# Residual buffer of the last sequence, order of the first loads on the sync queue, and start order of the expert phase on the scalar engine

A Trainium2 kernel in raw Bass, reviewed for correctness before it was run.

## The reference

~~~python
import numpy as np
import jax
import jax.numpy as jnp
def _softmax(x, axis=-1):
    return jax.nn.softmax(x, axis=axis)
def _gelu(x):
    return jax.nn.gelu(x, approximate=True)
def _silu(x):
    return jax.nn.silu(x)
def _sigmoid(x):
    return jax.nn.sigmoid(x)
def _layernorm(x, axis=-1, eps=1e-05):
    m = jnp.mean(x, axis=axis, keepdims=True)
    v = jnp.var(x, axis=axis, keepdims=True)
    return (x - m) / jnp.sqrt(v + eps)
def _scatter_add(tgt, idx, src, axis=0):
    return tgt.at[idx].add(src)
def _segment_sum(src, seg, n):
    return jax.ops.segment_sum(src, seg, n)
kernel_name = 'mk_xattn_ffn_d1_seqx_r2_db2d44'
def setup_inputs(seed: int=0):
    np.random.seed(seed)
    _w = jnp.asarray
    def _rec_inputs():
        import jax
        import jax.numpy as jnp
        _rk = jax.random.key(seed)
        x = 7.22e-05 + 1 * jax.random.normal(jax.random.fold_in(_rk, 1), (32, 512, 512), jnp.float32)
        _lenS = 512 - jax.random.randint(jax.random.fold_in(_rk, 7), (32,), 0, max(1, 512 // 4) + 1, jnp.int32)
        _lenS2 = 512 - jax.random.randint(jax.random.fold_in(_rk, 8), (32,), 0, max(1, 512 // 4) + 1, jnp.int32)
        _ctx_1024P = jax.random.normal(jax.random.fold_in(_rk, 11), (32, 16, 512), jnp.float32)
        _ctx_1024c = jax.random.dirichlet(jax.random.fold_in(_rk, 511), 0.3 * jnp.ones((16,), jnp.float32), (32, 512))
        _ctx_1024t = jnp.einsum('bsk,bkd->bsd', _ctx_1024c, _ctx_1024P)
        _ctx_1024t = _ctx_1024t * jax.lax.rsqrt(jnp.mean(jnp.square(_ctx_1024t)) + 1e-12) * 0.953939
        ctx_1024 = 4.13588e-05 + 0.999923 * (_ctx_1024t + 0.3 * jax.random.normal(jax.random.fold_in(_rk, 611), (32, 512, 512), jnp.float32))
        return (x, ctx_1024)
    x, ctx_1024 = _rec_inputs()
    def _L0_xattn_setup():
        import jax, jax.numpy as jnp
        import numpy as np
        R = 3.9
        STRENGTH = 0.1
        N_ITER = 10
        I0 = 1.0
        OMEGA = 1.0
        KWAVE = 2.0
        ALPHA_BASE = 1.0
        LC = 0.5
        DE = 2.0
        CHIRP_N = 1
        AMIN = 0.1
        AMAX = 3.0
        FD = 1.5
        T = 0.0
        ATT_ALPHA = 1.5
        EPS = 1e-10
        FCI = 0.7
        STAB = 0.8
        DEMAND = 0.6
        BASE = 0.5
        SENS = 1.0
        DECAY = 0.1
        B, S, D4 = (4, 1024, 512)
        def hamilton(a, b):
            aw, ax, ay, az = jnp.split(a, 4, axis=-1)
            bw, bx, by, bz = jnp.split(b, 4, axis=-1)
            w = aw * bw - ax * bx - ay * by - az * bz
            x = aw * bx + ax * bw + ay * bz - az * by
            y = aw * by - ax * bz + ay * bw + az * bx
            z = aw * bz + ax * by - ay * bx + az * bw
            return jnp.concatenate([w, x, y, z], axis=-1)
        key = jax.random.key(seed)
        ks = jax.random.split(key, 8)
        sc = 0.02
        return {'query': jax.random.normal(ks[0], (B, S, D4), jnp.float32), 'memory': jax.random.normal(ks[1], (B, S, D4), jnp.float32), 'Wq': jax.random.normal(ks[2], (D4, D4), jnp.float32) * sc, 'bq': jnp.zeros((D4,), jnp.float32), 'Wk': jax.random.normal(ks[3], (D4, D4), jnp.float32) * sc, 'bk': jnp.zeros((D4,), jnp.float32), 'Wv': jax.random.normal(ks[4], (D4, D4), jnp.float32) * sc, 'bv': jnp.zeros((D4,), jnp.float32)}
    _L0_xattn_all = _L0_xattn_setup()
    _L0_xattn_in = {k: v for k, v in _L0_xattn_all.items() if k in ('Wq', 'bq', 'Wk', 'bk', 'Wv', 'bv')}
    del _L0_xattn_all
    def _L0_ffn_setup():
        import jax, jax.numpy as jnp
        import numpy as np
        B, L, H, E, I = (4, 1024, 512, 8, 2048)
        S = B * L
        CAP_FACTOR_EVAL = 2.0
        MIN_CAP = 4
        _cap = int(np.floor(CAP_FACTOR_EVAL * S / E))
        _cap += _cap % 2
        CAPACITY = max(_cap, MIN_CAP)
        def _layer_norm(x, g, b, eps=1e-05):
            mu = x.mean(-1, keepdims=True)
            var = ((x - mu) ** 2).mean(-1, keepdims=True)
            return (x - mu) * jax.lax.rsqrt(var + eps) * g + b
        key = jax.random.key(seed)
        ks = jax.random.split(key, 8)
        gate_std = float(np.sqrt(0.1 / H))
        return {'inputs': jax.random.normal(ks[0], (B, L, H), jnp.float32), 'gate_weight': jax.random.normal(ks[1], (E, H), jnp.float32) * gate_std, 'ln_gamma': jnp.ones((H,), jnp.float32), 'ln_beta': jnp.zeros((H,), jnp.float32), 'wi': jax.random.normal(ks[2], (E, H, I), jnp.float32) * float(1.0 / np.sqrt(H)), 'wo': jax.random.normal(ks[3], (E, I, H), jnp.float32) * float(1.0 / np.sqrt(I)), 'conf_w1': jax.random.normal(ks[4], (H // 2, H), jnp.float32) * float(np.sqrt(2.0 / (H + H // 2))), 'conf_b1': -jnp.ones((H // 2,), jnp.float32), 'conf_w2': jax.random.normal(ks[5], (1, H // 2), jnp.float32) * float(np.sqrt(2.0 / (1 + H // 2))), 'conf_b2': -jnp.ones((1,), jnp.float32), 'comp_w': jax.random.normal(ks[6], (1, H), jnp.float32) * float(1.0 / np.sqrt(H)), 'comp_b': jnp.zeros((1,), jnp.float32)}
    _L0_ffn_all = _L0_ffn_setup()
    _L0_ffn_in = {k: v for k, v in _L0_ffn_all.items() if k in ('gate_weight', 'ln_gamma', 'ln_beta', 'wi', 'wo', 'conf_w1', 'conf_b1', 'conf_w2', 'conf_b2', 'comp_w', 'comp_b')}
    del _L0_ffn_all
    return {'x': x, 'ctx_1024': ctx_1024, 'L0_xattn_Wq': _L0_xattn_in['Wq'], 'L0_xattn_bq': _L0_xattn_in['bq'], 'L0_xattn_Wk': _L0_xattn_in['Wk'], 'L0_xattn_bk': _L0_xattn_in['bk'], 'L0_xattn_Wv': _L0_xattn_in['Wv'], 'L0_xattn_bv': _L0_xattn_in['bv'], 'L0_ffn_gate_weight': _L0_ffn_in['gate_weight'], 'L0_ffn_ln_gamma': _L0_ffn_in['ln_gamma'], 'L0_ffn_ln_beta': _L0_ffn_in['ln_beta'], 'L0_ffn_wi': _L0_ffn_in['wi'], 'L0_ffn_wo': _L0_ffn_in['wo'], 'L0_ffn_conf_w1': _L0_ffn_in['conf_w1'], 'L0_ffn_conf_b1': _L0_ffn_in['conf_b1'], 'L0_ffn_conf_w2': _L0_ffn_in['conf_w2'], 'L0_ffn_conf_b2': _L0_ffn_in['conf_b2'], 'L0_ffn_comp_w': _L0_ffn_in['comp_w'], 'L0_ffn_comp_b': _L0_ffn_in['comp_b']}
def reference(x, ctx_1024, L0_xattn_Wq, L0_xattn_bq, L0_xattn_Wk, L0_xattn_bk, L0_xattn_Wv, L0_xattn_bv, L0_ffn_gate_weight, L0_ffn_ln_gamma, L0_ffn_ln_beta, L0_ffn_wi, L0_ffn_wo, L0_ffn_conf_w1, L0_ffn_conf_b1, L0_ffn_conf_w2, L0_ffn_conf_b2, L0_ffn_comp_w, L0_ffn_comp_b):
    import jax
    import jax.numpy as jnp
    def _L0_xattn_ref(query, memory, Wq, bq, Wk, bk, Wv, bv):
        import jax, jax.numpy as jnp
        import numpy as np
        R = 3.9
        STRENGTH = 0.1
        N_ITER = 10
        I0 = 1.0
        OMEGA = 1.0
        KWAVE = 2.0
        ALPHA_BASE = 1.0
        LC = 0.5
        DE = 2.0
        CHIRP_N = 1
        AMIN = 0.1
        AMAX = 3.0
        FD = 1.5
        T = 0.0
        ATT_ALPHA = 1.5
        EPS = 1e-10
        FCI = 0.7
        STAB = 0.8
        DEMAND = 0.6
        BASE = 0.5
        SENS = 1.0
        DECAY = 0.1
        B, S, D4 = (4, 1024, 512)
        def hamilton(a, b):
            aw, ax, ay, az = jnp.split(a, 4, axis=-1)
            bw, bx, by, bz = jnp.split(b, 4, axis=-1)
            w = aw * bw - ax * bx - ay * by - az * bz
            x = aw * bx + ax * bw + ay * bz - az * by
            y = aw * by - ax * bz + ay * bw + az * bx
            z = aw * bz + ax * by - ay * bx + az * bw
            return jnp.concatenate([w, x, y, z], axis=-1)
        s = jax.nn.sigmoid(jnp.linalg.norm(query, axis=-1))
        for _ in range(N_ITER):
            s = R * s * (1.0 - s)
        q = query * (1.0 + STRENGTH * (s[..., None] - 0.5))
        seq = q.shape[1]
        alpha = float(np.clip(ALPHA_BASE * (1.0 + LC * (FD - DE) / DE), AMIN, AMAX))
        beta = 2 * CHIRP_N + 1 - 2 * FD
        lam = jnp.arange(seq, dtype=q.dtype) / seq
        wave = I0 * jnp.sin(OMEGA * T + alpha * lam) * jnp.cos(OMEGA * T - KWAVE * lam + beta * lam ** 2)
        q = q * (1.0 + 0.1 * wave[None, :, None])
        dop = (1 - DECAY) * BASE + DECAY * jax.nn.sigmoid(jnp.float32(FCI * SENS))
        ser = (1 - DECAY) * BASE + DECAY * jax.nn.sigmoid(jnp.float32(STAB * SENS))
        nor = (1 - DECAY) * BASE + DECAY * jax.nn.sigmoid(jnp.float32(DEMAND * SENS))
        mem = memory * (0.4 * dop + 0.3 * ser + 0.3 * nor)
        Q = q @ Wq.T + bq
        K = mem @ Wk.T + bk
        V = mem @ Wv.T + bv
        Qf = jnp.fft.fft(Q, axis=-2)
        Kf = jnp.fft.fft(K, axis=-2)
        Vf = jnp.fft.fft(V, axis=-2)
        kidx = jnp.arange(seq, dtype=jnp.float32)
        filt = jnp.exp(1j * ATT_ALPHA * jnp.arctan(jnp.log(kidx + EPS)))[None, :, None]
        QK = hamilton(Qf * filt, Kf * filt)
        QKV = hamilton(QK, Vf * filt)
        attended = jnp.fft.ifft(QKV, axis=-2).real.astype(query.dtype)
        return attended
    def _L0_ffn_ref(inputs, gate_weight, ln_gamma, ln_beta, wi, wo, conf_w1, conf_b1, conf_w2, conf_b2, comp_w, comp_b):
        import jax, jax.numpy as jnp
        import numpy as np
        B, L, H, E, I = (4, 1024, 512, 8, 2048)
        S = B * L
        CAP_FACTOR_EVAL = 2.0
        MIN_CAP = 4
        _cap = int(np.floor(CAP_FACTOR_EVAL * S / E))
        _cap += _cap % 2
        CAPACITY = max(_cap, MIN_CAP)
        def _layer_norm(x, g, b, eps=1e-05):
            mu = x.mean(-1, keepdims=True)
            var = ((x - mu) ** 2).mean(-1, keepdims=True)
            return (x - mu) * jax.lax.rsqrt(var + eps) * g + b
        tokens = inputs.reshape(-1, H)
        residual = tokens
        tokens = _layer_norm(tokens, ln_gamma, ln_beta)
        complexity_score = jax.nn.sigmoid(tokens @ comp_w.T + comp_b).mean()
        hdn = jax.nn.relu(tokens @ conf_w1.T + conf_b1)
        confidence_score = jax.nn.sigmoid(hdn @ conf_w2.T + conf_b2).mean()
        logits = tokens.astype(jnp.float32) @ gate_weight.astype(jnp.float32).T
        probs = jax.nn.softmax(logits, axis=-1)
        top1 = jnp.argmax(logits, axis=-1)
        onehot = jax.nn.one_hot(top1, E, dtype=jnp.int32)
        rank_e = jnp.cumsum(onehot, axis=0) - onehot
        rank = jnp.sum(rank_e * onehot, axis=-1)
        keep = rank < CAPACITY
        weight = jnp.take_along_axis(probs, top1[:, None], axis=-1)[:, 0]
        weight = (weight * keep).astype(tokens.dtype)
        slot = jnp.where(keep, rank, 0)
        dispatch = jnp.zeros((E, CAPACITY, H), tokens.dtype)
        dispatch = dispatch.at[top1, slot].add(tokens * keep[:, None])
        h = jax.nn.gelu(jnp.einsum('ech,ehi->eci', dispatch, wi), approximate=False)
        expert_out = jnp.einsum('eci,eih->ech', h, wo)
        combined = weight[:, None] * expert_out[top1, slot]
        out = (residual + combined).reshape(inputs.shape)
        return out
    x = x + _L0_xattn_ref(_layernorm(x, axis=-1), ctx_1024, L0_xattn_Wq, L0_xattn_bq, L0_xattn_Wk, L0_xattn_bk, L0_xattn_Wv, L0_xattn_bv)
    x = x + _L0_ffn_ref(_layernorm(x, axis=-1), L0_ffn_gate_weight, L0_ffn_ln_gamma, L0_ffn_ln_beta, L0_ffn_wi, L0_ffn_wo, L0_ffn_conf_w1, L0_ffn_conf_b1, L0_ffn_conf_w2, L0_ffn_conf_b2, L0_ffn_comp_w, L0_ffn_comp_b)
    return x
_drawn_inputs = setup_inputs
def setup_inputs(seed=0):
    import zlib
    import numpy as np
    out = dict(_drawn_inputs(seed))
    spreads = {'L0_xattn_bq': (0.0, 0.1),
     'L0_xattn_bk': (0.0, 0.1),
     'L0_xattn_bv': (0.0, 0.1),
     'L0_ffn_ln_gamma': (1.0, 0.6),
     'L0_ffn_ln_beta': (0.0, 2.0),
     'L0_ffn_conf_b1': (-1.0, 0.2)}
    factors = {'L0_ffn_gate_weight': 30.773, 'L0_ffn_wi': 42.32, 'L0_ffn_wo': 34.922}
    for name, (base, spread) in spreads.items():
        noise = np.random.default_rng([zlib.crc32(name.encode()), seed]).standard_normal(out[name].shape)
        drawn = base * np.exp(spread * noise) if base else spread * noise
        out[name] = jnp.asarray(drawn.astype(out[name].dtype))
    for name, factor in factors.items():
        out[name] = (out[name] * factor).astype(out[name].dtype)
    return out
~~~

## The kernel before

This version passed the check below.

Parts that the change does not touch are left out, as marked.

~~~python
import concourse.bass as bass
import numpy as np
from concourse import mybir
from contextlib import ExitStack
P = 128
BATCH, SEQ, DIM = 32, 512, 512
ROWT = SEQ // P
CB = DIM // P
EXPERTS, INNER = 8, 2048
CAPACITY = 2 * (4 * 1024) // EXPERTS
SLOTS = EXPERTS * CAPACITY
META = 8
ROW = DIM + META
EPS = 1e-5
R_MAP, MAP_STEPS = 3.9, 10
SKIPPED = 1 << 20
GROUP = 512
GT = GROUP // P
ISTEPS = INNER // P
PAIRS = ISTEPS // 2
RING = 4
ROWS_AT = 5
# ... lines 23 to 56 left out
class Chain:
# ... lines 58 to 65 left out
    def wait(self, n=None):
        self.engine.wait_ge(self.sem, self.base + (self.n if n is None else n))
    def end(self):
        assert self.n == self.per, (self.n, self.per)
def wait(engine, sem, value):
    if not isinstance(value, int) or value > 0:
        engine.wait_ge(sem, value)
def xattn_moe_kernel(nc, x, ctx_in, wq, wk, wv, bq, bk, bv, gate, gamma, beta, wi, wo, out):
    f32, f32r, bf16 = mybir.dt.float32, mybir.dt.float32r, mybir.dt.bfloat16
    i32, u32 = mybir.dt.int32, mybir.dt.uint32
    ALU, ACT, AX = mybir.AluOpType, mybir.ActivationFunctionType, mybir.AxisListType
# ... lines 77 to 79 left out
    c_sgn = nc.inline_tensor(np.tile(np.repeat(quaternion_signs().reshape(1, 12), 8, 1), (16, 1)), "c_sgn").ap()
# ... lines 81 to 83 left out
    c_exp = nc.inline_tensor(np.tile(np.arange(EXPERTS, dtype=np.float32) - EXPERTS, (P, ROWT)), "c_exp").ap()
    bins_in = nc.dram_tensor("bins_in", [1, 6 * DIM], f32, kind="Internal").ap()
    bins_out = nc.dram_tensor("bins_out", [1, 2 * DIM], f32, kind="Internal").ap()
    slots = nc.dram_tensor("slots", [SLOTS, ROW], f32, kind="Internal").ap()
    outer = ExitStack()
    with outer:
        def sem(name):
            return outer.enter_context(nc.semaphore(name))
        eye = outer.enter_context(nc.sbuf_tensor("eye", [P, P], f32))
        gam, bet = (outer.enter_context(nc.sbuf_tensor(n, [P, CB], f32)) for n in ("gam", "bet"))
        w_raw = [outer.enter_context(nc.sbuf_tensor(f"w_raw{i}", [P, 2, 1024], f32)) for i in (0, 1)]
        raw_in = [sem(f"raw_in{i}") for i in (0, 1)]
        with ExitStack() as mem:
            def sb(name, shape, dt=f32):
                return mem.enter_context(nc.sbuf_tensor(name, shape, dt))
            def pb(name, shape):
                return mem.enter_context(nc.psum_tensor(name, shape, f32))
# ... lines 101 to 103 left out
            w_kh, w_kl, w_vh, w_vl = (sb(n, [P, CB, DIM], f32r) for n in ("w_kh", "w_kl", "w_vh", "w_vl"))
            c_high, c_low = (sb(n, [P, CB, 512], f32r) for n in ("c_high", "c_low"))
            pos = sb("pos", [P, ROWT])
            signs = sb("signs", [16, 3, 4, 8])
            tri, ones = sb("tri", [P, P], bf16), sb("ones", [P, P], bf16)
            token = sb("token", [P, ROWT])
            iota8 = sb("iota8", [P, ROWT, EXPERTS])
            gate_t = sb("gate_t", [P, CB, EXPERTS])
            gate_b = sb("gate_b", [P, CB, EXPERTS])
            gate_g = sb("gate_g", [P, CB, EXPERTS])
            gate_c = sb("gate_c", [P, EXPERTS])
            values = dict(minus_half=-0.5, half=0.5, minus_one=-1.0, zero=0.0, one=1.0, eps=EPS, dim=float(DIM), seq=float(SEQ),
                          inv_dim=1.0 / DIM, minus_inv_dim=-1.0 / DIM, inv_e=float(np.exp(-1.0)), r_map=R_MAP, strength=0.1, rest=1.0 - 0.1 * 0.5)
            const = {n: sb(n, [P, ROWT]) for n in values}
            bias16 = sb("bias16", [16, 3, 4, 8])
            running = sb("running", [P, EXPERTS])
            x_in, c_in = (w[:].rearrange("p a (b n) -> p (a b) n", n=DIM) for w in w_raw)
            x_res = sb("x_res", [P, ROWT, DIM])
            base = x_res
            q_rows = x_in
            q_fold, c_fold = (sb(n, [P, 2, 2, DIM]) for n in ("q_fold", "c_fold"))
            q_spec, c_spec = (sb(n, [P, CB, 512]) for n in ("q_spec", "c_spec"))
            re_buf = [sb(f"re{i}", [P, DIM]) for i in (0, 1)]
            s1, s2 = ([sb(f"{n}_{i}", [P, 2, 4, P]) for i in (0, 1)] for n in ("s1", "s2"))
            tri32, ones32 = s2[0][:, 0, 0], s2[0][:, 0, 1]
            prod = sb("prod", [P, 4, 2, DIM])
            kv_raw = prod[:].rearrange("p (w a) b n -> p w (a b) n", w=2)
            r_spec = sb("r_spec", [P, 2, 2, 4, P])
            real_row = sb("real_row", [1, 3, 2, DIM])
            real_in = sb("real_in", [16, 3, 2, 4, 8])
            real_t = sb("real_t", [16, 2, 4, 4, 8])
            real_u = sb("real_u", [16, 2, 4, 8])
            real_v = sb("real_v", [16, 2, 4, 8])
            real_p = sb("real_p", [16, 2, 4, 8])
            rows = sb("rows", [P, ROWT, ROW])
            x_tok = sb("x_tok", [P, ROWT, DIM])
            x_tok_t = [sb(f"x_tok_t{i}", [P, CB, P]) for i in (0, 1)]
            sum1, sum2, square1, square2, neg1, neg2 = (sb(n, [P, ROWT]) for n in ("sum1", "sum2", "square1", "square2", "neg1", "neg2"))
            unused = [[sb(f"unused{i}{j}", [P, DIM], bf16) for j in (0, 1)] for i in (0, 1)]
            st = [sb(f"st{i}", [P, ROWT]) for i in range(11)]
            q_scale, q_bias = sb("q_scale", [P, ROWT]), sb("q_bias", [P, ROWT])
# ... lines 145 to 155 left out
            xt_ps = [pb(f"xt_ps{i}", [P, 512]) for i in (0, 1)]
            even_ps, odd_ps = pb("even_ps", [P, 512]), pb("odd_ps", [P, 512])
            SETUP_DMAS = 15
            ZEROED = len(values) + 4
# ... lines 160 to 166 left out
            slots_clear = sem("slots_clear")
            x_loaded, c_loaded, res_loaded = sem("x_loaded"), sem("c_loaded"), sem("res_loaded")
            real_left, real_back = sem("real_left"), sem("real_back")
            real_loaded, real_stored = sem("real_loaded"), sem("real_stored")
            base_stored, scattered = sem("base_stored"), sem("scattered")
            sums1 = sem("sums1")
            stat1 = sem("stat1")
            q_ready = sem("q_ready")
            qf_ready, cf_ready = sem("qf_ready"), sem("cf_ready")
            f1_mm, f1_ev = sem("f1_mm"), sem("f1_ev")
            f2_mm, re_ready, conv = sem("f2_mm"), sem("re_ready"), sem("conv")
            ham = sem("ham")
# ... lines 179 to 181 left out
            g_mm, g_ev, logit_mm = sem("g_mm"), sem("g_ev"), sem("logit_mm")
            route, exp_done, rank_mm = sem("route"), sem("exp_done"), sem("rank_mm")
            real_step = sem("real_step")
            SUMS, STAT1, STAT2, CONV, HAM, UNF, ROUTE, REAL = 8, 46, 12, 24, 54, 8, 16, 27
            HAM_E, HAM_O = 27, 54
            PROJ = [(0, 0), (0, 1), (0, 2), (1, 0), (1, 1), (1, 2)]
            def seq(v, b):
                return v[bass.ds(b, 1), :, :].rearrange("a (t p) n -> p (a t) n", p=P)
            with nc.Block() as block:
                @block.sync
                def _(sp):
                    def load_x(b):
                        wait(sp, qf_ready, b * 2)
                        sp.dma_start(x_in, seq(x, b)).then_inc(x_loaded, 16)
                    def load_c(b):
                        wait(sp, cf_ready, b * 2)
                        sp.dma_start(c_in, seq(ctx_in, b)).then_inc(c_loaded, 16)
                    def batch(b, back, ahead):
                        if not back:
                            load_res(b)
                        if ahead:
                            load_c(b + 2)
                        sp.wait_ge(re_ready, b * 6 + 3)
                        sp.dma_start(bins_in, real_row[:].rearrange("o a s n -> o (a s n)")).then_inc(real_left, 16)
                        sp.wait_ge(real_left, b * 16 + 16)
                        sp.dma_start(real_in[:].rearrange("q a s c e -> q (a s c) e"),
                                     bins_in.rearrange("o (k q e) -> q (o k) e", q=16, e=8)).then_inc(real_loaded, 16)
                        if ahead:
                            load_x(b + 2)
                        sp.wait_ge(real_step, b * REAL + REAL)
                        sp.dma_start(bins_out.rearrange("o (k q e) -> q (o k) e", q=16, e=8),
                                     real_p[:].rearrange("q s c e -> q (s c) e")).then_inc(real_back, 16)
                        sp.wait_ge(ham, b * HAM + HAM_E)
                        sp.wait_ge(real_back, b * 16 + 16)
                        sp.dma_start(r_spec[0:1, 0].rearrange("o s c e -> o (s c e)"), bins_out).then_inc(real_stored, 16)
                        if back:
                            store(b - 1)
                            load_res(b)
                    def load_res(b):
                        wait(sp, base_stored, b * 16)
                        sp.dma_start(x_res[:], seq(x, b)).then_inc(res_loaded, 16)
                    def store(b):
                        sp.wait_ge(base_ready, b * 4 + 4)
                        sp.dma_start(seq(out, b), base[:]).then_inc(base_stored, 16)
                    load_x(0)
                    load_c(0)
                    sp.dma_start(fwd[:].rearrange("p a b c -> p (a b c)"), c_fwd).then_inc(fwd_in, 16)
                    sp.dma_start(pos[:], c_pos).then_inc(pos_in, 16)
                    for dst, src in ((signs[:].rearrange("p a b c -> p (a b c)"), c_sgn),
                                     (tri32, c_tri), (eye[:], c_eye), (token[:], c_tok),
                                     (iota8[:].rearrange("p t e -> p (t e)"), c_exp),
                                     (w_q[:], wq.rearrange("(k p) n -> p k n", p=P)),
                                     (kv_raw[:, 0], wk.rearrange("(k p) n -> p k n", p=P)),
                                     (kv_raw[:, 1], wv.rearrange("(k p) n -> p k n", p=P)),
                                     (inv[:].rearrange("p a b c -> p (a b c)"), c_inv),
                                     (gate_t[:], gate.rearrange("(k p) e -> p k e", p=P)),
                                     (gam[:], gamma),
                                     (bet[:], beta)):
                        sp.dma_start(dst, src).then_inc(consts_in, 16)
                    for a, v in enumerate((bq, bk, bv)):
                        sp.dma_start(bias16[:, a], v.rearrange("(c q e) -> q c e", c=4, q=16)).then_inc(consts_in, 16)
                    sp.wait_ge(setup_v, 1)
                    for t in range(ROWT):
                        sp.dma_start(slots.rearrange("(s t p) n -> p s t n", t=ROWT, p=P)[:, :, t, :],
                                     rows[:, 0:1, :].broadcast_to([P, SLOTS // (ROWT * P), ROW])
                                     ).then_inc(slots_clear, 16)
                    load_x(1)
                    load_c(1)
                    batch(0, False, True)
                    with sp.Fori(1, BATCH - 2) as b:
                        batch(b, True, True)
                    batch(BATCH - 2, True, False)
                    batch(BATCH - 1, True, False)
                    sp.wait_ge(qf_ready, BATCH * 2)
                    sp.wait_ge(cf_ready, BATCH * 2)
                    for k in range(2):
                        load_weights(sp, w_raw, raw_in, wi, wo, 0, k)
                    store(BATCH - 1)
                    sp.wait_ge(base_stored, 16 * BATCH)
                    sp.wait_ge(scattered, 64 * BATCH)
                @block.tensor
                def _(pe):
                    pe.wait_ge(fwd_in, 16)
                    def dft(b, folded, ready, first_unit):
                        pe.wait_ge(ready, b * 2 + 2)
                        for u in range(4):
                            if u < 2:
                                wait(pe, f1_ev, b * 8 + first_unit)
                            else:
                                pe.wait_ge(f1_ev, b * 8 + first_unit + u - 1)
                            ps = xt_ps[u % 2]
                            for eo in range(2):
                                for t in range(2):
                                    last = nc.tensor.matmul(ps[:, eo * 256:eo * 256 + 256],
                                                            folded[:, eo, t, u * P:(u + 1) * P], fwd[:, t, eo, :],
                                                            start=(t == 0), stop=(t == 1))
                            last.then_inc(f1_mm, 1)
                    def project(b, k, slots=(0, 1)):
                        tile, which = PROJ[k]
                        wh, wl = ((w_kh, w_kl), (w_vh, w_vl))[which - 1]
                        terms = ((q_spec, w_q),) if which == 0 else ((c_high, wh), (c_low, wh), (c_high, wl))
                        if k == 0 and 0 in slots:
                            pe.wait_ge(f1_ev, b * 8 + 8)
                        if k == 1:
# ... lines 286 to 288 left out
                        for s in slots:
                            for c in range(CB):
                                for n, (spec, w) in enumerate(terms):
                                    last = nc.tensor.matmul(pair[k % 2][:, s, :],
                                                            spec[:, c, tile * 256 + s * P:tile * 256 + (s + 1) * P],
                                                            w[:, c, :], start=(c == 0 and n == 0),
                                                            stop=(c == CB - 1 and n == len(terms) - 1))
                        if 1 in slots:
                            last.then_inc(f2_mm, 1)
                    def inverse(b, t):
                        if t == 0:
                            pe.wait_ge(ham, b * HAM + HAM_O)
                            pe.wait_ge(real_stored, b * 16 + 16)
                            wait(pe, route, b * ROUTE)
                        for tile, ps in ((0, even_ps), (1, odd_ps)):
                            if t:
                                pe.wait_ge(unfold, b * UNF + (2 if tile == 0 else 4))
                            for s in range(2):
                                last = nc.tensor.matmul(ps[:], inv[:, tile, s, t * P:(t + 1) * P],
# ... lines 308 to 349 left out
                    project(0, 2)
                    def batch(b, back, ahead):
                        project(b, 3)
                        if back:
# ... lines 354 to 361 left out
                        router(b - 1, b * 8 + (16 if ahead else 8), back, ahead)
                    def router(b, f1_done, back, ahead):
                        if ahead:
                            project(b + 2, 0, (0,))
# ... lines 366 to 391 left out
                def _(act):
# ... lines 393 to 417 left out
                    def sum_x2(b, t):
                        row_sum(b, t, rows, sum2, (unfold, b * UNF + UNF), (stat2, b * STAT2), sums2, unused[1])
                    def square_x2(b, t):
                        square_sum(b, t, rows, neg2, square2, (stat2, b * STAT2 + 1), sums2, unused[1])
                    def all_tiles(b, *steps):
                        for step in steps:
                            for t in range(ROWT):
                                step(b, t)
                    def q_of(b):
                        act.wait_ge(stat1, b * STAT1 + STAT1)
                        for t in range(ROWT):
                            nc.scalar.activation(q_rows[:, t, :], x_in[:, t, :], ACT.Identity, bias=q_bias[:, t:t + 1],
                                                 scale=q_scale[:, t:t + 1]).then_inc(q_ready, 1)
                    def spectra(b, spec, first_unit, free, between):
                        for u in range(4):
                            act.wait_ge(f1_mm, b * 8 + first_unit + u + 1)
                            if u == 0:
                                wait(act, *free)
# ... lines 436 to 442 left out
                    def real_parts(b, k):
                        tile, which = PROJ[k]
                        act.wait_ge(f2_mm, b * 6 + k + 1)
                        if k == 0:
                            wait(act, real_loaded, b * 16)
                        if tile == 0:
                            nc.scalar.activation(real_row[0:1, which], pair[k % 2][0:1, :, :], ACT.Copy)
                        wait(act, conv, b * CONV + (k - 1) * 4)
                        nc.scalar.activation(re_buf[k % 2][:], pair[k % 2][:, 0, :], ACT.Copy).then_inc(re_ready, 1)
                    def tokens(b):
                        act.wait_ge(stat2, b * STAT2 + STAT2)
                        wait(act, logit_mm, b * 4)
                        for t in range(ROWT):
                            nc.scalar.activation(x_tok[:, t, :], rows[:, t, 0:DIM], ACT.Identity,
                                                 bias=rows[:, t, DIM + 3:DIM + 4],
                                                 scale=rows[:, t, DIM + 2:DIM + 3]).then_inc(tok_ready, 1)
                    def base_of(b):
                        for t in range(ROWT):
                            nc.scalar.activation(base[:, t, :], rows[:, t, 0:DIM], ACT.Identity,
                                                 bias=rows[:, t, DIM + 5:DIM + 6],
                                                 scale=rows[:, t, DIM + 4:DIM + 5]).then_inc(base_ready, 1)
                    def token_blocks(b, tiles):
                        for t in tiles:
                            act.wait_ge(g_mm, b * 4 + t + 1)
                            if t < 2:
                                wait(act, logit_mm, b * 4)
                            else:
                                act.wait_ge(logit_mm, b * 4 + t - 1)
                            nc.scalar.activation(x_tok_t[t % 2][:].rearrange("p c e -> p (c e)"), xt_ps[t % 2][:],
                                                 ACT.Copy).then_inc(g_ev, 1)
                    def exps(b):
                        act.wait_ge(route, b * ROUTE + 3)
                        nc.scalar.activation(e_over[:], over[:], ACT.Exp).then_inc(exp_done, 1)
                    def spectra_c(b, *between):
                        spectra(b, c_spec, 0, (c_split, b * 2), between)
                    def spectra_q(b, *between):
                        spectra(b, q_spec, 4, (f2_mm, b * 6 - 2), between)
# ... lines 480 to 487 left out
                    real_parts(0, 1)
                    def batch(b, back, ahead, ahead2):
                        if ahead:
                            q_of(b + 1)
                        real_parts(b, 2)
                        real_parts(b, 3)
                        real_parts(b, 4)
                        of_x2 = [[(step, b - 1)] if back else [] for step in (sum_x2, square_x2)]
                        of_x = [[(step, b + 2)] if ahead2 else [] for step in (sum_x, square_x)]
                        if ahead:
                            spectra_c(b + 1, *of_x[0])
                        if back:
                            all_tiles(b - 1, sum_x2)
                        if ahead:
                            spectra_q(b + 1, *of_x2[1], *of_x[1])
                        else:
                            all_tiles(b - 1, square_x2)
                        real_parts(b, 5)
                        if back:
                            tokens(b - 1)
                            token_blocks(b - 1, (0, 1))
                        if ahead:
                            context_high(b + 1)
                            real_parts(b + 1, 0)
                        if back:
                            token_blocks(b - 1, (2, 3))
                            base_of(b - 1)
                        if ahead:
                            real_parts(b + 1, 1)
                        if back:
                            exps(b - 1)
                    batch(0, False, True, True)
# ... lines 520 to 529 left out
                def _(pool):
# ... lines 531 to 545 left out
                    def stats1(b):
# ... lines 547 to 555 left out
                        c.step(tv(n2, n2, k["dim"], ALU.mult)); c.wait()
                        c.step(tv(norm, n2, k["half"], ALU.pow)); c.wait()
                        c.step(tv(e, k["inv_e"], norm, ALU.pow)); c.wait()
                        c.step(tv(e, e, k["one"], ALU.add)); c.wait()
                        c.step(tv(s, e, k["minus_one"], ALU.pow)); c.wait()
# ... lines 561 to 621 left out
                    def scatter(b):
                        pool.wait_ge(route, b * ROUTE + ROUTE)
                        pool.wait_ge(base_ready, b * 4 + 4)
                        tv(token[:], token[:], k["seq"], ALU.add).then_inc(token_next, 1)
                        for t in range(ROWT):
                            nc.gpsimd.indirect_dma_start(
                                slots, bass.IndirectOffsetOnAxis(ap=slot_i[:, t:t + 1].bitcast(u32), axis=0),
                                rows[:, t, :], None, bounds_check=SLOTS - 1, oob_is_err=False).then_inc(scattered, 16)
                    def batch(b, product, router, ahead):
                        if product:
# ... lines 632 to 662 left out
                def _(dve):
# ... lines 664 to 666 left out
                    def fold(b, src, dst, ready, source, users):
                        dve.wait_ge(*source)
                        wait(dve, f1_mm, users)
                        for eo, op in ((0, ALU.add), (1, ALU.subtract)):
                            v.tensor_tensor(dst[:, eo], src[:, 0:2], src[:, 2:4], op).then_inc(ready, 1)
# ... lines 672 to 712 left out
                    def down(s, start):
                        out_ = []
                        for slot in range(2):
                            r = s[:, slot, start:start + 1, :]
                            out_.append(bass.AP(r.tensor, r.offset, [list(r.ap[0]), [-P, 2], [1, P]]))
                        return out_
                    def view(s, slot, first_, steps):
                        r = s[:, slot, first_:first_ + 1, :]
                        return bass.AP(r.tensor, r.offset, [list(r.ap[0]), [steps[0] * P, 2], [steps[1] * P, 2], [1, P]])
                    def hamilton(b, k, between=None):
                        products(b, k)
# ... lines 724 to 726 left out
                    def products(b, k):
                        l, r = s1[PROJ[k][0]], s2[PROJ[k][1] - 1]
                        dve.wait_ge(conv, b * CONV + (k + 1) * 4)
                        wait(dve, ham, hc.base + hc.n)
                        for m, (i, j) in enumerate(((0, 0), (1, 1), (0, 1), (1, 0))):
                            o = prod[:, m].rearrange("p w (h l e) -> p w h l e", h=2, l=2)
# ... lines 733 to 743 left out
                        hc.step(v.tensor_tensor(l[:, :, 0:4:3, :], parts[:, :, 0, 0:4:3], parts[:, :, 1, 0:4:3], ALU.subtract))
                    def back_to_parts(b, tile):
                        hc.wait()
                        r = r_spec[:, tile].rearrange("p s (h l) e -> p s h l e", h=2)
                        s = s1[tile]
                        d_c = down(s, 3)
                        both = bass.AP(d_c[0].tensor, d_c[0].offset, [list(d_c[0].ap[0]), [4 * P, 2], [-P, 2], [1, P]])
                        hc.step(v.tensor_tensor(r[:, :, :, 0], s[:, :, 0:2, :], both, ALU.add))
                        hc.step(v.tensor_tensor(r[:, 0, :, 1], s[:, 1, 0:2, :], d_c[1], ALU.subtract))
                        hc.step(v.tensor_tensor(r[:, 1, :, 1], d_c[0], s[:, 0, 0:2, :], ALU.subtract))
                    def add_attended(b, t):
                        if t == 0:
                            uc.begin(b)
                            dve.wait_ge(res_loaded, b * 16 + 16)
                            wait(dve, scattered, b * 64)
                            wait(dve, base_ready, b * 4)
                        lo, hi = rows[:, t, 0:DIM], rows[:, t + 2, 0:DIM]
                        dve.wait_ge(inv_mm, b * 4 + 2 * t + 1)
                        uc.step(v.tensor_tensor(lo, x_res[:, t, :], even_ps[:], ALU.add))
                        n = uc.step(v.tensor_tensor(hi, x_res[:, t + 2, :], even_ps[:], ALU.add))
                        dve.wait_ge(inv_mm, b * 4 + 2 * t + 2)
                        uc.wait(n)
                        uc.step(v.tensor_tensor(lo, lo, odd_ps[:], ALU.add))
                        uc.step(v.tensor_tensor(hi, hi, odd_ps[:], ALU.subtract))
                        if t == 1:
                            uc.end()
                    def choose(b):
                        dve.wait_ge(logit_mm, b * 4 + 4)
                        wait(dve, rank_mm, b)
                        ro.begin(b)
                        lg = even_ps[:, 0:ROWT * EXPERTS].rearrange("p (t e) -> p t e", t=ROWT)
                        ro.step(v.tensor_tensor(logit[:], lg, bass.AP(gate_c[:].tensor, gate_c[:].offset, [list(gate_c[:].ap[0]), [0, ROWT], [1, EXPERTS]]), ALU.add)); ro.wait()
                        ro.step(v.tensor_reduce(top[:], logit[:], AX.X, ALU.max)); ro.wait()
                        ro.step(v.tensor_tensor(over[:], logit[:], top[:].unsqueeze(2).broadcast_to([P, ROWT, EXPERTS]), ALU.subtract)); ro.wait()
                        ro.step(v.scalar_tensor_tensor(cand[:], over[:], 0.0, iota8[:], ALU.is_ge, ALU.mult)); ro.wait()
                        ro.step(v.tensor_reduce(first[:], cand[:], AX.X, ALU.min)); ro.wait()
                        ro.step(v.tensor_tensor(onehot[:], iota8[:], first[:].unsqueeze(2).broadcast_to([P, ROWT, EXPERTS]), ALU.is_equal))
                    def place(b):
                        dve.wait_ge(exp_done, b + 1)
                        ro.step(v.tensor_reduce(denom[:], e_over[:], AX.X, ALU.add)); ro.wait()
                        ro.step(v.reciprocal(rows[:, :, DIM + 1], denom[:]))
                        wait(dve, token_next, b)
                        ro.step(v.tensor_scalar(rows[:, :, DIM].bitcast(i32), token[:], 1.0, None, ALU.mult))
                        dve.wait_ge(rank_mm, b + 1)
                        rk = odd_ps[:, 0:ROWT * EXPERTS].rearrange("p (t e) -> p t e", t=ROWT)
# ... lines 789 to 798 left out
                    convert(0, 1)
                    def batch(b, back, ahead, ahead2):
                        hc.begin(b, 12)
                        convert(b, 2)
                        if ahead:
                            folds_q(b + 1)
                        if back:
                            add_attended(b - 1, 0)
                        hamilton(b, 2)
                        convert(b, 3)
                        if back:
                            add_attended(b - 1, 1)
                        wait(dve, inv_mm, b * 4)
# ... lines 812 to 816 left out
                        convert(b, 5)
                        hamilton(b, 5, (lambda: context_low(b + 1)) if ahead else None)
                        if ahead:
                            convert(b + 1, 0)
# ... lines 821 to 852 left out
def experts(nc, outer, slots, eye, gam, bet, w_raw, raw_in, wi, wo, out):
    f32, f32r, u32 = mybir.dt.float32, mybir.dt.float32r, mybir.dt.uint32
    ALU, ACT = mybir.AluOpType, mybir.ActivationFunctionType
    def sem(name):
        return outer.enter_context(nc.semaphore(name))
    with ExitStack() as mem:
        def sb(name, shape, dt=f32):
            return mem.enter_context(nc.sbuf_tensor(name, shape, dt))
        def pb(name, shape):
            return mem.enter_context(nc.psum_tensor(name, shape, f32))
# ... lines 863 to 887 left out
        with nc.Block() as block:
# ... lines 889 to 989 left out
            def _(act):
                def norm(e, g):
                    n = group(e, g)
                    act.wait_ge(got_in[g], e * 16 + 16)
                    wait(act, tr_mm, n * CB)
                    for t in range(GT):
                        nc.scalar.activation(normed[:, t, :], got[g][:, t, 0:DIM], ACT.Identity,
                                             bias=got[g][:, t, DIM + 3:DIM + 4],
                                             scale=got[g][:, t, DIM + 2:DIM + 3]).then_inc(normed_ready, 1)
                def affine(e, g, c):
                    n = group(e, g) * CB + c
                    act.wait_ge(tr_mm, n + 1)
                    wait(act, tl_ready, n - 1)
                    nc.scalar.activation(tok32[c % 2][:], tr_ps[c % 2][:], ACT.Identity, bias=bet[:, c:c + 1],
                                         scale=gam[:, c:c + 1]).then_inc(tv_ready, 1)
                def weight_high(e, g, k):
                    n = group(e, g) * PAIRS + k
                    if k % 2 == 0:
                        act.wait_ge(raw_in[0], (group(e, g) * (PAIRS // 2) + k // 2) * 32 + 32)
                    else:
                        act.wait_ge(raw_in[1], (group(e, g) * (PAIRS // 2) + k // 2) * 32 + 32)
                    wait(act, out_mm, (n - RING + 1) * 2)
                    nc.scalar.activation(w_h[k % RING][:], w_raw[k % 2][:], ACT.Copy).then_inc(wh_ready, 1)
                def gelu_of(e, g, i):
# ... lines 1014 to 1016 left out
                    nc.scalar.activation(act32[i % 2][:], hid_ps[i % 2][:], ACT.Gelu).then_inc(gelu, 1)
                def residual(e, g):
                    n = group(e, g)
                    wait(act, mixed_ready, n * GT)
                    for t in range(GT):
                        nc.scalar.activation(res[:, t, :], got[g][:, t, 0:DIM], ACT.Identity,
                                             bias=got[g][:, t, DIM + 5:DIM + 6],
                                             scale=got[g][:, t, DIM + 4:DIM + 5]).then_inc(res_ready, 1)
                def expert(e, more):
                    for g in range(2):
                        for i in range(ISTEPS):
                            gelu_of(e, g, i)
                            if i % 2 == 1:
                                k = i // 2 + 2
                                if k < PAIRS:
                                    weight_high(e, g, k)
                                elif g == 0:
                                    weight_high(e, 1, k - PAIRS)
                                elif more:
                                    weight_high(e + 1, 0, k - PAIRS)
                            if i == 4:
                                residual(e, g)
                            if g == 0 or more:
                                if i == 6:
                                    norm(e + g, 1 - g)
                                if 8 <= i < 8 + CB:
                                    affine(e + g, 1 - g, i - 8)
                norm(0, 0)
                weight_high(0, 0, 0)
                weight_high(0, 0, 1)
                for c in range(CB):
                    affine(0, 0, c)
                expert(0, True)
                with act.Fori(1, EXPERTS - 1) as e:
                    expert(e, True)
                expert(EXPERTS - 1, False)
            @block.vector
            def _(dve):
                v = nc.vector
                def token_split(e, g, c):
                    n = group(e, g) * CB + c
                    dve.wait_ge(tv_ready, n + 1)
                    v.tensor_copy(tok_h[g][:, c, :], tok32[c % 2][:]).then_inc(th_ready, 1)
                    dve.wait_ge(th_ready, n + 1)
                    v.tensor_tensor(tok_l[g][:, c, :], tok32[c % 2][:], tok_h[g][:, c, :].bitcast(f32),
                                    ALU.subtract).then_inc(tl_ready, 1)
                def weight_low(e, g, k):
                    n = group(e, g) * PAIRS + k
                    dve.wait_ge(wh_ready, n + 1)
# ... lines 1066 to 1082 left out
                def expert(e, more):
                    for g in range(2):
                        for i in range(ISTEPS):
                            split(e, g, i)
                            if i % 2 == 1:
# ... lines 1088 to 1092 left out
                                elif more:
                                    weight_low(e + 1, 0, k - PAIRS)
                            if 8 <= i < 8 + CB and (g == 0 or more):
                                token_split(e + g, 1 - g, i - 8)
                        mix(e, g)
# ... lines 1098 to 1105 left out
def kernel(**inputs):
# ... lines 1107 to 1114 left out
    for name in names:
# ... lines 1116 to 1120 left out
        args.append(nc.dram_tensor(f"in_{name}", a.shape, mybir.dt.from_np(a.dtype), kind="ExternalInput").ap())
    out = nc.dram_tensor("out", (BATCH, SEQ, DIM), mybir.dt.float32, kind="ExternalOutput").ap()
# ... lines 1123 to 1126 left out
~~~

## The change

The final sequence's residual no longer waits for `x_res` to be stored and freed. It is loaded early into `c_fold`, which is idle once the last context transform has read it, and its base rows are written and stored from there. The loads of `x(1)`, `ctx(1)` and the first residual move ahead of the large slot-clearing writes, so that those writes do not delay them. In the expert phase the first two weight conversions run before the first normalisation, because their data is already on chip.

~~~diff
--- before.py
+++ after.py
@@ -118,12 +118,15 @@
             bias16 = sb("bias16", [16, 3, 4, 8])
             running = sb("running", [P, EXPERTS])
             x_in, c_in = (w[:].rearrange("p a (b n) -> p (a b) n", n=DIM) for w in w_raw)
             x_res = sb("x_res", [P, ROWT, DIM])
-            base = x_res
             q_rows = x_in
             q_fold, c_fold = (sb(n, [P, 2, 2, DIM]) for n in ("q_fold", "c_fold"))
             q_spec, c_spec = (sb(n, [P, CB, 512]) for n in ("q_spec", "c_spec"))
+            def last_sequence(b):
+                return isinstance(b, int) and b == BATCH - 1
+            def residual(b):
+                return c_fold[:].rearrange("p a t n -> p (a t) n") if last_sequence(b) else x_res[:]
             re_buf = [sb(f"re{i}", [P, DIM]) for i in (0, 1)]
             s1, s2 = ([sb(f"{n}_{i}", [P, 2, 4, P]) for i in (0, 1)] for n in ("s1", "s2"))
             tri32, ones32 = s2[0][:, 0, 0], s2[0][:, 0, 1]
             prod = sb("prod", [P, 4, 2, DIM])
@@ -196,9 +199,9 @@
                     def load_c(b):
                         wait(sp, cf_ready, b * 2)
                         sp.dma_start(c_in, seq(ctx_in, b)).then_inc(c_loaded, 16)
                     def batch(b, back, ahead):
-                        if not back:
+                        if last_sequence(b):
                             load_res(b)
                         if ahead:
                             load_c(b + 2)
                         sp.wait_ge(re_ready, b * 6 + 3)
@@ -215,15 +218,19 @@
                         sp.wait_ge(real_back, b * 16 + 16)
                         sp.dma_start(r_spec[0:1, 0].rearrange("o s c e -> o (s c e)"), bins_out).then_inc(real_stored, 16)
                         if back:
                             store(b - 1)
-                            load_res(b)
+                            if not last_sequence(b):
+                                load_res(b)
                     def load_res(b):
-                        wait(sp, base_stored, b * 16)
-                        sp.dma_start(x_res[:], seq(x, b)).then_inc(res_loaded, 16)
+                        if last_sequence(b):
+                            sp.wait_ge(f1_mm, b * 8 + 4)
+                        else:
+                            wait(sp, base_stored, b * 16)
+                        sp.dma_start(residual(b), seq(x, b)).then_inc(res_loaded, 16)
                     def store(b):
                         sp.wait_ge(base_ready, b * 4 + 4)
-                        sp.dma_start(seq(out, b), base[:]).then_inc(base_stored, 16)
+                        sp.dma_start(seq(out, b), residual(b)).then_inc(base_stored, 16)
                     load_x(0)
                     load_c(0)
                     sp.dma_start(fwd[:].rearrange("p a b c -> p (a b c)"), c_fwd).then_inc(fwd_in, 16)
                     sp.dma_start(pos[:], c_pos).then_inc(pos_in, 16)
@@ -239,15 +246,16 @@
                                      (bet[:], beta)):
                         sp.dma_start(dst, src).then_inc(consts_in, 16)
                     for a, v in enumerate((bq, bk, bv)):
                         sp.dma_start(bias16[:, a], v.rearrange("(c q e) -> q c e", c=4, q=16)).then_inc(consts_in, 16)
+                    load_x(1)
+                    load_c(1)
+                    load_res(0)
                     sp.wait_ge(setup_v, 1)
                     for t in range(ROWT):
                         sp.dma_start(slots.rearrange("(s t p) n -> p s t n", t=ROWT, p=P)[:, :, t, :],
                                      rows[:, 0:1, :].broadcast_to([P, SLOTS // (ROWT * P), ROW])
                                      ).then_inc(slots_clear, 16)
-                    load_x(1)
-                    load_c(1)
                     batch(0, False, True)
                     with sp.Fori(1, BATCH - 2) as b:
                         batch(b, True, True)
                     batch(BATCH - 2, True, False)
@@ -457,9 +465,9 @@
                                                  bias=rows[:, t, DIM + 3:DIM + 4],
                                                  scale=rows[:, t, DIM + 2:DIM + 3]).then_inc(tok_ready, 1)
                     def base_of(b):
                         for t in range(ROWT):
-                            nc.scalar.activation(base[:, t, :], rows[:, t, 0:DIM], ACT.Identity,
+                            nc.scalar.activation(residual(b)[:, t, :], rows[:, t, 0:DIM], ACT.Identity,
                                                  bias=rows[:, t, DIM + 5:DIM + 6],
                                                  scale=rows[:, t, DIM + 4:DIM + 5]).then_inc(base_ready, 1)
                     def token_blocks(b, tiles):
                         for t in tiles:
@@ -758,10 +766,10 @@
                             wait(dve, scattered, b * 64)
                             wait(dve, base_ready, b * 4)
                         lo, hi = rows[:, t, 0:DIM], rows[:, t + 2, 0:DIM]
                         dve.wait_ge(inv_mm, b * 4 + 2 * t + 1)
-                        uc.step(v.tensor_tensor(lo, x_res[:, t, :], even_ps[:], ALU.add))
-                        n = uc.step(v.tensor_tensor(hi, x_res[:, t + 2, :], even_ps[:], ALU.add))
+                        uc.step(v.tensor_tensor(lo, residual(b)[:, t, :], even_ps[:], ALU.add))
+                        n = uc.step(v.tensor_tensor(hi, residual(b)[:, t + 2, :], even_ps[:], ALU.add))
                         dve.wait_ge(inv_mm, b * 4 + 2 * t + 2)
                         uc.wait(n)
                         uc.step(v.tensor_tensor(lo, lo, odd_ps[:], ALU.add))
                         uc.step(v.tensor_tensor(hi, hi, odd_ps[:], ALU.subtract))
@@ -1040,11 +1048,11 @@
                                 if i == 6:
                                     norm(e + g, 1 - g)
                                 if 8 <= i < 8 + CB:
                                     affine(e + g, 1 - g, i - 8)
-                norm(0, 0)
                 weight_high(0, 0, 0)
                 weight_high(0, 0, 1)
+                norm(0, 0)
                 for c in range(CB):
                     affine(0, 0, c)
                 expert(0, True)
                 with act.Fori(1, EXPERTS - 1) as e:
~~~

## The check

The check is the build for the chip, then a run in the instruction-level simulator with its race detector on. The run must end, and the outputs must be finite and agree with the reference within bounds. The ways it can end:

A. it passes
B. a data race: two accesses to the same memory (SBUF, PSUM or DRAM) that nothing orders, a PSUM bank conflict among them
C. a semaphore race: a wait that different increments can meet, or an increment or clear that is not ordered with a wait and can change what the wait sees
D. deadlock or hang: instructions wait on each other for ever, whether the build finds the cycle, the simulator stops, or the run times out
E. NaN or inf turns up in an output or on the way
F. wrong values: finite, but they differ from the reference by more than the check allows
G. a read of memory that was never written or still holds another tile's data, or an access out of bounds
H. the build refuses the kernel: no space, an operand or instruction that the hardware rules do not allow, or a check of the builder such as low-precision accumulation
I. the chip stops the program with an error

## The review, before the run

**Count of residual loads.** `load_res(0)` is now in the prologue. The loop `sp.Fori(1, BATCH - 2)` and `batch(30)` load 1 to 30 after `store(b - 1)`. `batch(31)` loads 31 at its head, and the `not last_sequence(b)` guard prevents a second load. That gives 32 loads, or 512 increments, against a last wait of 31*16+16 = 512. The counts match.

**Order of residual loads (least trusted).** All these DMAs increment the one semaphore `res_loaded`. DVE waits for each with `dve.wait_ge(res_loaded, b * 16 + 16)`.

- Before the change, `load_res(b)` waited for `base_stored` at b*16. That required store b-1, hence `base_ready`, hence `add_attended(b-1)`, which had already passed its own `res_loaded` wait. Only one load was ever in flight.
- Now `load_res(31)` waits only for `f1_mm` at 31*8+4 = 252, the end of the context transform of sequence 31.
- The ACT program runs `spectra_c(31)` in its batch 30, before `base_of(29)`. `load_res(30)` comes after `store(29)`, which needs `base_of(29)`. So `f1_mm` has already reached 252 when SP issues `load_res(30)`.
- SP then enters `batch(31)`, and its first act is `load_res(31)`. Nothing on SP waits for load 30 to land.
- DVE waits for 496 before `add_attended(30, 0)` reads `x_res`. The semaphore stands at 480 with two DMAs of 16 outstanding, so increments of load 31 can help it reach 496 while part of `x_res` is unwritten.

The Trainium skill's page "DMA: Bandwidth & Descriptors" describes this case: a shared semaphore can be filled by a later transfer's early completions, and the issuing queue does not order completions. Separate destinations do not help, because the ambiguity lies in the count. A separate semaphore for the last load, or an SP wait for `res_loaded` at 496 before it, would close this. Neither is present.

**`c_fold` reuse.** Its last writer is the fold of context 31, and its last reader is the DFT counted by `f1_mm` up to 252. Context units come first (`first_unit` 0 against 4 for the query), so the wait covers every read. No sequence 32 refills it.

**Base rows of sequence 31.** `add_attended(31)` reads `c_fold`, ACT overwrites it after `unfold`/`stat2`, and `store(31)` waits for `base_ready` at 128. All three call `residual(31)` with a Python integer. Loop registers and b-1 = 30 select `x_res`, so the views agree.

**`base_stored`.** Stores 30 and 31 may now overlap, but the only later wait is for 512, which needs both in full. The same wait keeps `c_fold` live until the phase ends.

**Prologue.** `load_x(1)` waits for `qf_ready` 2 and `load_c(1)` for `cf_ready` 2, now ahead of `setup_v` and the clears. All setup constants are issued earlier, so the first folds can run. This deadlocks only if some engine waits for `slots_clear` before the first fold. `rows` is next written by `add_attended(0)` in batch 1, so an early wait has no purpose, but its line is not shown. `load_res(0)` lands early in `x_res`, and no visible setup line uses that buffer.

**Expert phase.** `weight_high(0,0,0)` and `(0,0,1)` need `raw_in` at 32, which the first phase loads, and no `out_mm`. Moving `norm(0, 0)` after them creates no visible cycle.

**Shapes and numerics.** `c_fold` [P,2,2,DIM] rearranges to [P,4,DIM] fp32, the same as `x_res`. The arithmetic is unchanged.

Chances: A 0.15, B 0.08, C 0.65, D 0.07, E 0.01, F 0.01, G 0.01, H 0.02, I 0.00.

Forecast: C.

## The result

The version failed with a semaphore race.

~~~text
SemaphoreRace: DVE (I-2983) waits for semaphore $115 res_loaded >= 496, which can be met by SP (I-168) (incremented it to 496) and also by SP (I-170) (incremented it to 512): on hardware the wait may pass after either.
~~~

## The repair

A later version passed the same check. Against the failing version:

~~~diff
--- before.py
+++ after.py
@@ -163,18 +163,19 @@
             fwd_in, pos_in, consts_in = sem("fwd_in"), sem("pos_in"), sem("consts_in")
             zeroed = sem("zeroed")
             token_next = sem("token_next")
             setup_v = sem("setup_v")
             setup_mm = sem("setup_mm")
             scaled = sem("scaled")
             w_split, c_split = sem("w_split"), sem("c_split")
             slots_clear = sem("slots_clear")
             x_loaded, c_loaded, res_loaded = sem("x_loaded"), sem("c_loaded"), sem("res_loaded")
+            last_res_loaded = sem("last_res_loaded")
             real_left, real_back = sem("real_left"), sem("real_back")
             real_loaded, real_stored = sem("real_loaded"), sem("real_stored")
             base_stored, scattered = sem("base_stored"), sem("scattered")
             sums1 = sem("sums1")
             stat1 = sem("stat1")
             q_ready = sem("q_ready")
             qf_ready, cf_ready = sem("qf_ready"), sem("cf_ready")
             f1_mm, f1_ev = sem("f1_mm"), sem("f1_ev")
             f2_mm, re_ready, conv = sem("f2_mm"), sem("re_ready"), sem("conv")
@@ -218,21 +219,22 @@
                         sp.wait_ge(real_back, b * 16 + 16)
                         sp.dma_start(r_spec[0:1, 0].rearrange("o s c e -> o (s c e)"), bins_out).then_inc(real_stored, 16)
                         if back:
                             store(b - 1)
                             if not last_sequence(b):
                                 load_res(b)
                     def load_res(b):
                         if last_sequence(b):
                             sp.wait_ge(f1_mm, b * 8 + 4)
+                            sp.dma_start(residual(b), seq(x, b)).then_inc(last_res_loaded, 16)
                         else:
                             wait(sp, base_stored, b * 16)
-                        sp.dma_start(residual(b), seq(x, b)).then_inc(res_loaded, 16)
+                            sp.dma_start(residual(b), seq(x, b)).then_inc(res_loaded, 16)
                     def store(b):
                         sp.wait_ge(base_ready, b * 4 + 4)
                         sp.dma_start(seq(out, b), residual(b)).then_inc(base_stored, 16)
                     load_x(0)
                     load_c(0)
                     sp.dma_start(fwd[:].rearrange("p a b c -> p (a b c)"), c_fwd).then_inc(fwd_in, 16)
                     sp.dma_start(pos[:], c_pos).then_inc(pos_in, 16)
                     for dst, src in ((signs[:].rearrange("p a b c -> p (a b c)"), c_sgn),
                                      (tri32, c_tri), (eye[:], c_eye), (token[:], c_tok),
@@ -756,19 +758,22 @@
                         s = s1[tile]
                         d_c = down(s, 3)
                         both = bass.AP(d_c[0].tensor, d_c[0].offset, [list(d_c[0].ap[0]), [4 * P, 2], [-P, 2], [1, P]])
                         hc.step(v.tensor_tensor(r[:, :, :, 0], s[:, :, 0:2, :], both, ALU.add))
                         hc.step(v.tensor_tensor(r[:, 0, :, 1], s[:, 1, 0:2, :], d_c[1], ALU.subtract))
                         hc.step(v.tensor_tensor(r[:, 1, :, 1], d_c[0], s[:, 0, 0:2, :], ALU.subtract))
                     def add_attended(b, t):
                         if t == 0:
                             uc.begin(b)
-                            dve.wait_ge(res_loaded, b * 16 + 16)
+                            if last_sequence(b):
+                                dve.wait_ge(last_res_loaded, 16)
+                            else:
+                                dve.wait_ge(res_loaded, b * 16 + 16)
                             wait(dve, scattered, b * 64)
                             wait(dve, base_ready, b * 4)
                         lo, hi = rows[:, t, 0:DIM], rows[:, t + 2, 0:DIM]
                         dve.wait_ge(inv_mm, b * 4 + 2 * t + 1)
                         uc.step(v.tensor_tensor(lo, residual(b)[:, t, :], even_ps[:], ALU.add))
                         n = uc.step(v.tensor_tensor(hi, residual(b)[:, t + 2, :], even_ps[:], ALU.add))
                         dve.wait_ge(inv_mm, b * 4 + 2 * t + 2)
                         uc.wait(n)
                         uc.step(v.tensor_tensor(lo, lo, odd_ps[:], ALU.add))
~~~

## Which parts matter

Each of these was run through the same check:

- only the part of the repair at lines 172 to 172 (from `real_left, real_back = sem("real_left"), sem("real_back")`) of the failing version: failed with a semaphore race, as before
- the repair without its part at lines 227 to 229 (from `else:`) of the failing version: failed with a semaphore race, as before
- the repair without its part at lines 765 to 765 (from `dve.wait_ge(res_loaded, b * 16 + 16)`) of the failing version: deadlocked ("DeadlockException: Deadlock detected! / simulate(): machine quiescent with 33 timeline(s) still parked — deadlock: /   core 0 I-1494: parked on SemWait { wait: SyncWait { sync_type: semaphore, id: 135, ant_name: Some("unfold"), wait_mode: sem_ge_imm, wait_value: Some(256), wait_reg: None }, receive_overhead_ns: 4 }")

## Why

**The fault.** Two loads increment one semaphore, and nothing orders the second load's increment against the wait for the first. Both come from the last line of the failing `load_res`: `sp.dma_start(residual(b), seq(x, b)).then_inc(res_loaded, 16)`. The reader is `dve.wait_ge(res_loaded, b * 16 + 16)` in `add_attended`.

**The arithmetic.** Sequence b's load raises `res_loaded` to 16(b + 1).

- The tool's 496 is 30 * 16 + 16, so the DVE wait is the one in `add_attended(30, 0)`.
- The increment to 496 is the load of sequence 30. The increment to 512 is the load of sequence 31.

**What ordered them before.** Every load after the first waited with `wait(sp, base_stored, b * 16)`; for sequence 0 the value is 0 and no wait is emitted. For sequence 31 that needed the store of 30, which needed `base_ready` from `base_of(30)`. The base rows of 30 come from the rows `add_attended(30)` writes, after its own wait had passed. So only one residual load was ever outstanding.

**What the change removed.** For sequence 31 the wait is now `sp.wait_ge(f1_mm, b * 8 + 4)`, that is 252. It shows that the context transform has finished reading `c_fold`. It says nothing about load 30 or about the DVE wait.

On SP, `batch(30)` ends with `load_res(30)`, and `batch(31)` begins with `load_res(31)`. By the ACT batch body, `spectra_c(b + 1, ...)` stands before `base_of(b - 1)`. Hence `f1_mm` has reached 252 by the time `store(29)` allows `load_res(30)`. The new wait is already satisfied, and load 31 follows load 30 at once. The two loads have different destinations, but that does not separate their counts.

**The repair.** It adds `last_res_loaded`. Load 31 increments only that semaphore, and `add_attended(31, 0)` waits with `dve.wait_ge(last_res_loaded, 16)`. `res_loaded` then receives 31 loads and ends at 496. Those loads, after the first, still wait for `base_stored`, so at most one of them is outstanding. This is a cure: each count now has a single possible source, and the early load into `c_fold` stays.

**What the runs of parts show.**

- The declaration alone failed as before, since it changes no increment and no wait.
- Without the `load_res` part (lines 227 to 229), load 31 still increments `res_loaded`, and the same kind of race came back.
- Without the part at line 765, the run deadlocked. In code order, SP raises `last_res_loaded`, and `add_attended(31, 0)` on DVE still waits for `res_loaded` at 512. That count stops at 496. Later in the chain, ACT's `sum_x2(31)` waits for `unfold` at 31 * 8 + 8 = 256, which needs that DVE step. The parked wait for `unfold` at 256 agrees with this. Its engine is not named in the message.

So the producer part removes the race, and the consumer part keeps the kernel from hanging.

**Lines without a part in it.** The early `load_x(1)`, `load_c(1)` and `load_res(0)`, the `c_fold` views in `base_of`, `store` and `add_attended`, and the move of `norm(0, 0)` all stay in the version that passed.

**Not settled.** No run shows wrong values. How often the DVE wait would pass too early in real timing is also not shown.

## On a chip

It can do harm on a chip: the Trainium skill's page "DMA: Bandwidth & Descriptors" reports stale data on trn2 when two transfers in flight share a semaphore, because the later one's early engine completions fill the count. Here DVE could read parts of `x_res` that still hold the base rows of sequence 29, giving wrong output for sequence 30. No chip run of this kernel is shown, and the likelihood depends on timing that is not shown either.

## The review in hindsight

The forecast was right, and the review named the exact wait (496), the two loads and the missing order. The deciding step was to ask what the replaced `base_stored` wait had ordered besides the buffer: "Only one load was ever in flight." It then checked that the new `f1_mm` wait was already met when load 30 is issued, and that "Separate destinations do not help, because the ambiguity lies in the count."

One statement goes further than the evidence. The review says that either a separate semaphore or "an SP wait for `res_loaded` at 496 before it, would close this". The repair confirms the separate semaphore. The SP wait was not run. It would ensure that load 30 had landed before load 31 starts, but DVE's wait could still meet a count of 512, and nothing shown tells whether the detector accepts that.

## What to carry to other kernels

When a wait that guards buffer reuse is replaced because the data moves to another buffer, list everything else the old wait ordered. Here it also kept two DMAs that share one semaphore from being in flight together. For each wait on a DMA semaphore, check that no later transfer can increment the same semaphore while a transfer that the wait counts is still in flight, even when the destinations differ. If one can, give it its own semaphore and move both the increment and the wait, since moving only the increment deadlocked here.
